# A change to a kernel

A Trainium2 kernel in raw Bass. Each change is traced through the code before it is run; then its result is given, and at the end why.

## The inputs

From the reference program:

~~~python
kernel_name = 'mk_decoder_preln_d1_seqx_r8_0a733c'
~~~

The reference program's inputs, by name, type and shape:

~~~text
x: float32 [32, 64, 512]
ctx_4096: float32 [32, 64, 512]
pos_BxS2: int32 [32, 64]
mask_BxSxS2_ik0: int32 [32, 64, 64]
L0_attn_w_q: float32 [512, 512]
L0_attn_w_k: float32 [512, 512]
L0_attn_w_v: float32 [512, 512]
L0_attn_w_o: float32 [512, 512]
L0_xattn_Wq: float32 [512, 4096]
L0_xattn_Wk: float32 [512, 1024]
L0_xattn_Wv: float32 [512, 1024]
L0_xattn_Wo: float32 [4096, 512]
L0_ffn_gate: float32 [8, 16]
L0_ffn_kernel: float32 [512, 512]
L0_ffn_bias: float32 [512]
L0_ffn_lora_A: float32 [16, 32, 512]
L0_ffn_lora_B: float32 [16, 512, 32]
L0_ffn_lora_A_shared: float32 [32, 512]
L0_ffn_lora_B_shared: float32 [512, 32]
~~~

## The kernel

This version passes the check below. Parts that the changes do not touch are left out, as marked.

~~~python
import numpy as np
import concourse.bass as bass
from concourse import mybir
F32 = mybir.dt.float32
F32R = mybir.dt.float32r
I32 = mybir.dt.int32
ALU = mybir.AluOpType
ACT = mybir.ActivationFunctionType
AX = mybir.AxisListType
P = 128
BATCH, SEQ, HIDDEN = 32, 64, 512
TOKENS = BATCH * SEQ
TILES = TOKENS // P
BLOCK = 512
NB = TOKENS // BLOCK
TPB = BLOCK // P
KC = HIDDEN // P
EPS = 1e-5
H1, D1 = 32, 16
HPG1 = P // D1
G1 = H1 // HPG1
SETS = 2
# ... lines 23 to 28 left out
LB, NLORA, RANK = 8, 16, 32
NPC = P // RANK
NCH = NLORA // NPC
def need(engine, semaphore, value):
    if not isinstance(value, int) or value > 0:
        engine.wait_ge(semaphore, value)
# ... lines 35 to 38 left out
def product3(nc, out, chunks, before=lambda c: None):
# ... lines 40 to 44 left out
        mm = nc.tensor.matmul(out, ll, rh, start=False, stop=(c == last))
# ... lines 46 to 60 left out
    def sb(self, name, shape, dt=F32):
        return self.stack.enter_context(self.nc.sbuf_tensor(self.prefix + name, shape, dt))
    def ps(self, name, shape=(P, 512)):
        return self.stack.enter_context(self.nc.psum_tensor(self.prefix + name, list(shape), F32))
# ... lines 65 to 70 left out
        self.index, self.parts = index, parts
# ... lines 72 to 77 left out
    def finish_vector(self, nc, dve, part=0):
        tiles, first = self.parts[part], self.var_base + self.before(part)
        cols = slice(tiles[0], tiles[-1] + 1)
# ... lines 81 to 88 left out
    def finish_scalar(self, nc, act, part=0):
        cols = slice(self.parts[part][0], self.parts[part][-1] + 1)
# ... lines 91 to 97 left out
        tr = nc.tensor.transpose(out[:, c * P:(c + 1) * P], src[:, c * P:(c + 1) * P], ident[:, :])
# ... lines 99 to 103 left out
class KeysAndValues:
    def __init__(self, nc, m, base, banks, x, norm1, ident, drams, wv1_hi, wv1_lo):
# ... lines 106 to 109 left out
        def sb(name, at, shape, dt=F32):
            return nc.alloc_sbuf_tensor_at("p1_" + name, shape, dt, offset=base + at)
# ... lines 112 to 124 left out
        ps_r, ps_k, ps_v = banks
# ... lines 126 to 136 left out
        part_hi, ready = {w: m.sem(f"p1_part_hi_{w}") for w in "kv"}, {w: m.sem(f"p1_ready_{w}") for w in "kv"}
        c_part, c_ready = m.sem("p1_c_part"), m.sem("p1_c_ready")
        k_done, v_done, k_terms, k_added, v_copied = (m.sem("p1_" + n) for n in ("k_done", "v_done", "k_terms", "k_added", "v_copied"))
        k_stored, v_stored = [m.sem(f"p1_k_stored{i}") for i in range(2)], [m.sem(f"p1_v_stored{i}") for i in range(2)]
        wv1_in, wv1_part, wv1_ready = (m.sem("p1_" + n) for n in ("wv1_in", "wv1_part", "wv1_ready"))
        self.k_stored, self.tables_out, self.v_done, self.c_ready = k_stored, tables_out, v_done, c_ready
# ... lines 143 to 266 left out
        def vector(dve, extra):
# ... lines 268 to 270 left out
            def value_weights_lo(n):
                h, c = n // KC, n % KC
                dve.wait_ge(part_hi["v"], n + 1)
                cols = slice(h * BLOCK, (h + 1) * BLOCK)
                nc.vector.tensor_tensor(w_lo["v"][:, c, cols], raw["v"][:, c, cols], w_hi["v"][:, c, cols], ALU.subtract).then_inc(ready["v"], 1)
            def key_weights_lo(i):
                dve.wait_ge(part_hi["k"], i + 1)
                cols = slice(i * D2, (i + 1) * D2)
                nc.vector.tensor_tensor(w_lo["k"][:, :, cols], raw["k"][:, :, cols], w_hi["k"][:, :, cols], ALU.subtract).then_inc(ready["k"], 1)
# ... lines 280 to 282 left out
            def rotate(b, i):
# ... lines 284 to 288 left out
                rotate_terms(nc, ps_k[i % 2], cos_t[:, ds(b * BLOCK, BLOCK)], sin_t[:, ds(b * BLOCK, BLOCK)], k_out[i % 2], rb[i % 2]).then_inc(k_terms, 1)
            def first():
# ... lines 291 to 315 left out
        def tensor(pe, extra):
            def keys(b, i, before=lambda c: None):
                need(pe, k_terms, b * KVH + i - 1)
                cols = slice(i * D2, (i + 1) * D2)
                product3(nc, ps_k[i % 2][:, :], [(w_hi["k"][:, c, cols], w_lo["k"][:, c, cols], c_hi[b % 2][:, c, :], c_lo[b % 2][:, c, :])
                                                 for c in range(KC)], before).then_inc(k_done, 1)
            def values(b, i):
                need(pe, v_copied, i - TPB + 1 if b == 0 and i < TPB + 2 else b * KVH + i - 1)
                t, h = i % TPB, i // TPB
                tile, cols = slice(t * P, (t + 1) * P), slice(h * BLOCK, (h + 1) * BLOCK)
                product3(nc, values_bank(b, i)[:, :], [(c_hi[b % 2][:, c, tile], c_lo[b % 2][:, c, tile], w_hi["v"][:, c, cols], w_lo["v"][:, c, cols])
                                                 for c in range(KC)]).then_inc(v_done, 1)
            def first_values():
                for c in range(KC):
                    pe.wait_ge(c_ready, c + 1)
                    pe.wait_ge(ready["v"], c + 1)
                    for i in range(TPB):
# ... lines 333 to 336 left out
                        mm = nc.tensor.matmul(out, cl, wh, start=False, stop=(c == KC - 1))
                        if c == KC - 1:
                            mm.then_inc(v_done, 1)
            def first():
# ... lines 341 to 349 left out
                pe.wait_ge(row_in, 16 * TILES)
                for n in range(2 * NB):
                    blk, part = n // 2, n % 2
                    need(pe, row_copied, n - 1)
                    for t in range(TPB):
                        tr = nc.tensor.transpose(ps_r[part][:, t * P:(t + 1) * P], rows(blk * TPB + t)[:, part * D2:(part + 1) * D2], ident[:, :])
                    tr.then_inc(row_turned, 1)
# ... lines 357 to 364 left out
            blocks(first, body)
        self.sync, self.gpsimd, self.scalar, self.vector, self.tensor = sync, gpsimd, scalar, vector, tensor
def self_attention(nc, stack_type, x, norm1, norm2, ident, wv_dram, wq_dram, wk_dram, wo_dram, heads_dram, first_drams):
    with stack_type() as stack:
        m = Memory(nc, stack, "p3_")
# ... lines 370 to 380 stand in the diff
        raw = {w: m.sb(f"raw_{w}", [P, KC, P]) for w in "qk"}
        w_hi = {w: m.sb(f"w{w}_hi", [P, KC, P], F32R) for w in "qk"}
        w_lo = {w: m.sb(f"w{w}_lo", [P, KC, P], F32R) for w in "qk"}
# ... lines 384 to 407 stand in the diff
        part_hi = {w: m.sem(f"part_hi_{w}") for w in "qko"}
        ready = {w: m.sem(f"ready_{w}") for w in "qko"}
        heads_in, zeroed = m.sem("heads_in"), m.sem("zeroed")
        done = {"q": m.sem("q_done"), "k": m.sem("k_done")}
        q_spread, k_spread = m.sem("q_spread"), m.sem("k_spread")
# ... lines 413 to 423 stand in the diff
            return it % NB
        def value_parts(it, r, j):
            g, tiles = group_of(it), slice(block_of(it) * TPB, (block_of(it) + 1) * TPB)
            src = v1[r * SEQ:(r + 1) * SEQ, tiles, g * P:(g + 1) * P].rearrange("p t (c j d) -> p t c j d", j=2, d=D1)
            dst = v_x[it % 2][j * SEQ:(j + 1) * SEQ, :, :, j * D1:(j + 1) * D1].rearrange("p (t r) c d -> p t r c d", r=2)
            return dst[:, :, r, :, :], src[:, :, :, j, :]
        @block.sync
        def _(sp):
            kv.sync(sp)
            sp.dma_start(heads[:, :], heads_dram).then_inc(heads_in, 16)
# ... lines 434 to 440 left out
        def split_hi(act, w, g, after, count):
            need(act, raw_in[w], (g + 1) * 16)
            need(act, after, count)
            dst, src = (wo_hi[:, :], wo_raw[:, :]) if w == "o" else (w_hi[w][:, :, :], raw[w][:, :, :])
            nc.scalar.activation(dst, src, ACT.Copy).then_inc(part_hi[w], 1)
        def split_lo(dve, w, g):
            need(dve, part_hi[w], g + 1)
            if w == "o":
                sub = nc.vector.tensor_tensor(wo_lo[:, :], wo_raw[:, :], wo_hi[:, :], ALU.subtract)
            else:
                sub = nc.vector.tensor_tensor(w_lo[w][:, :, :], raw[w][:, :, :], w_hi[w][:, :, :], ALU.subtract)
            sub.then_inc(ready[w], 1)
        @block.tensor
        def _(pe):
# ... lines 455 to 503 stand in the diff
                need(pe, ready["o"], group_of(it) + 1)
                need(pe, y_added, it * 2 + t // 2)
                product3(nc, ps_y[:, t % 2, :], [(o_hi[:, t * P:(t + 1) * P], o_lo[:, t * P:(t + 1) * P],
                                                  wo_hi[:, :], wo_lo[:, :])]).then_inc(y_done, 1)
            def turn_tile(t):
                need(pe, xn_ready, t + 1)
                need(pe, tile_lo, t - 1)
                for c in range(KC):
                    tr = nc.tensor.transpose(ps_t[t % 2][:, c * P:(c + 1) * P], xn[t % 2][:, c * P:(c + 1) * P], ident[:, :])
                tr.then_inc(transposed, 1)
            def values(t):
# ... lines 515 to 518 left out
                product3(nc, ps_v[t % 2][:, :], [(xt_hi[:, c, tile], xt_lo[:, c, tile], wv_hi[:, c, :], wv_lo[:, c, :])
                                                 for c in range(KC)]).then_inc(v_done, 1)
# ... lines 521 to 525 left out
            for t in range(TILES):
                if 0 < t < TILES - 1:
                    turn_tile(t + 1)
                values(t)
                if t == 8:
                    project("q", 0)
                if t == 9:
                    project("k", 0)
# ... lines 534 to 588 stand in the diff
            def tile_parts_hi(t):
                need(act, transposed, t + 1)
                need(act, kv.wv1_ready, KC)
                nc.scalar.activation(xt_hi[:, :, t * P:(t + 1) * P], ps_t[t % 2].rearrange("p (c n) -> p c n", c=KC), ACT.Copy).then_inc(tile_hi, 1)
            def copy_values(t):
                need(act, v_done, t + 1)
                nc.scalar.activation(v1[:, t, :], ps_v[t % 2][:, :], ACT.Copy).then_inc(v_copied, 1)
            def beside_values(b, i):
                if b == NB - 1 and i == 0:
                    norm1.finish_scalar(nc, act)
                if b == NB - 1 and i == KVH - 1:
                    tile_parts_hi(0)
                    tile_parts_hi(1)
            kv.scalar(act, beside_values)
            for t in range(1, TILES):
                if t > 1:
                    tile_parts_hi(t)
# ... lines 606 to 669 stand in the diff
                need(dve, y_added, it * 2 + pair)
                xs = x[:, first:first + 2, :]
                nc.vector.tensor_tensor(xs, ps_y[:, :, :], xs, ALU.add).then_inc(y_added, 1)
                if group_of(it) == G1 - 1:
                    need(dve, y_added, it * 2 + pair + 1)
                    for t in range(2):
                        norm2.collect(nc, first + t)
            def normalise_tile(t):
                need(dve, transposed, t - 1)
                norm1.apply(nc, xn[t % 2][:, :], t).then_inc(xn_ready, 1)
# ... lines 680 to 689 left out
            kv.vector(dve, beside_values)
            need(dve, kv.tables_out, 16 * 2 * NB)
            need(dve, kv.k_stored[0], 16 * NB * KVH // 2)
            for t in range(TILES):
                if 0 < t < TILES - 1:
                    normalise_tile(t + 1)
# ... lines 696 to 747 stand in the diff
                pool.wait_ge(v_placed, it + 1)
            kv.gpsimd(pool)
            need(pool, kv.v_done, NB * KVH)
            for buffer in v_x:
# ... lines 752 to 764 stand in the diff
        SCALE = 1.0 / float(np.sqrt(np.float32(D2)))
        ITS, H = KVH * NB, HPG2
        PAIR, UT = 2, TPB // 2
        UB = UT * P // SEQ
        SETS = PAIR * UB
        HALVES = 2 * ITS
        base = nc.sbuf_base
# ... lines 772 to 784 left out
        pn = [m.sb(f"pn{i}", [P, SETS, SEQ]) for i in range(2)]
        xn = [pn[i].rearrange("p j k -> p (j k)") for i in range(2)]
        pt_hi, pt_lo = (m.sb(n, [P, UT, H * SEQ], F32R) for n in ("pt_hi", "pt_lo"))
        mx, total, inv = (m.sb(n, [P, SETS]) for n in ("mx", "total", "inv"))
        o_hi, o_lo = (m.sb(n, [P, UT, H, 2, SEQ], F32R) for n in ("o_hi", "o_lo"))
        ps_s, ps_p = m.ps("ps_s"), m.ps("ps_p")
        ps_q, ps_o, ps_y = ([m.ps(f"{n}{i}") for i in range(2)] for n in ("ps_q", "ps_o", "ps_y"))
        ps_t = ps_o
# ... lines 793 to 798 left out
        s_done, s_bound, s_max, s_shifted = m.sem("s_done"), m.sem("s_bound"), m.sem("s_max"), m.sem("s_shifted")
        p_exp, p_sum, p_inv, p_norm, p_turned = (m.sem(n) for n in ("p_exp", "p_sum", "p_inv", "p_norm", "p_turned"))
        pt_part, pt_ready = m.sem("pt_part"), m.sem("pt_ready")
        pv_done, out_hi, out_lo, y_done, y_added = (m.sem(n) for n in ("pv_done", "out_hi", "out_lo", "y_done", "y_added"))
        def projections_over(engine):
            engine.wait_ge(q_done, ITS * H)
            engine.wait_ge(q_terms, ITS * H)
# ... lines 806 to 813 left out
        def _(sp):
# ... lines 815 to 827 left out
            for r in range(2):
                sp.dma_start(bound[r * SEQ:(r + 1) * SEQ, :, :].bitcast(I32), mask_dram).then_inc(mask_in, 16)
# ... lines 830 to 840 left out
        def split_q_hi(act, g, h):
            need(act, raw_in["q"][h % 2], (2 * g + h // 2 + 1) * 16)
            need(act, q_done, (g * NB - 1) * H + h + 1)
            nc.scalar.activation(w_hi["q"][h][:, :], raw["q"][h % 2][:, :], ACT.Copy).then_inc(part_hi["q"], 1)
# ... lines 845 to 847 left out
        def split_o_hi(act, g, h):
            need(act, raw_in["o"][h], (g + 1) * 16)
            need(act, y_done, g * NB * TPB)
            nc.scalar.activation(w_hi["o"][h][:, :], raw["o"][h][:, :], ACT.Copy).then_inc(part_hi["o"], 1)
# ... lines 852 to 855 left out
        def _(pe):
# ... lines 857 to 863 left out
            def scores(n):
# ... lines 865 to 876 left out
                mm.then_inc(s_done, 1)
            def turn(n):
                need(pe, p_norm, n + 1)
                need(pe, pt_ready, n)
                for t in range(UT):
                    for pair in range(PAIR):
                        i = t * PAIR + pair
                        tr = nc.tensor.transpose(ps_p[:, i * P:(i + 1) * P],
                                                 pn[n % 2][:, pair * UB + 2 * t:pair * UB + 2 * t + 2, :].rearrange("p b k -> p (b k)"), ident[:, :])
                tr.then_inc(p_turned, 1)
            def mix(n):
                it, half = n // 2, n % 2
                need(pe, v_ready, it + 1)
                need(pe, pt_ready, n + 1)
                need(pe, out_lo, n)
                for t in range(UT):
                    tile = slice((half * UT + t) * P, (half * UT + t + 1) * P)
                    for i, (v, pt) in enumerate(((v_hi, pt_hi), (v_hi, pt_lo), (v_lo, pt_hi))):
                        for r in range(2):
                            rows = slice(r * SEQ, (r + 1) * SEQ)
                            mm = nc.tensor.matmul(ps_o[r][:, t * H * SEQ:(t + 1) * H * SEQ], v[rows, tile], pt[rows, t, :],
                                                  start=(i == 0), stop=(i == 2))
                mm.then_inc(pv_done, 1)
            def output(n, t):
                if n < 0:
                    return
                need(pe, out_lo, n + 1)
                need(pe, ready["o"], 4 * (n // 2 // NB) + H)
                need(pe, y_added, n * UT + t - 1)
                for h in range(H):
                    oh, ol = (o[:, t, h, :, :].rearrange("p r q -> p (r q)") for o in (o_hi, o_lo))
                    nc.tensor.matmul(ps_y[t][:, :], oh, w_hi["o"][h][:, :], start=(h == 0), stop=False)
                    nc.tensor.matmul(ps_y[t][:, :], oh, w_lo["o"][h][:, :], start=False, stop=False)
                    mm = nc.tensor.matmul(ps_y[t][:, :], ol, w_hi["o"][h][:, :], start=False, stop=(h == H - 1))
                mm.then_inc(y_done, 1)
# ... lines 912 to 980 left out
            def exponentials(n):
                if n >= HALVES:
                    return
                need(act, s_shifted, n + 1)
                need(act, p_norm, n)
                nc.scalar.activation(p[:, :, :], s[:, :, :], ACT.Exp, scale=SCALE).then_inc(p_exp, 1)
# ... lines 987 to 990 left out
            def outputs_hi(n):
                if n < 0:
                    return
                need(act, pv_done, n + 1)
                need(act, y_done, n * UT)
                for r in range(2):
                    nc.scalar.activation(o_hi[:, :, :, r, :], ps_o[r][:, :].rearrange("p (t h q) -> p t h q", t=UT, h=H), ACT.Copy).then_inc(out_hi, 1)
# ... lines 998 to 1066 left out
            def invert(n):
                need(dve, p_exp, n + 1)
                nc.vector.tensor_reduce(total[:, :], p[:, :, :], AX.X, ALU.add).then_inc(p_sum, 1)
                need(dve, p_sum, n + 1)
                need(dve, p_norm, n)
                nc.vector.reciprocal(inv[:, :], total[:, :]).then_inc(p_inv, 1)
# ... lines 1073 to 1083 left out
            def outputs_lo(n):
                if n < 0:
                    return
                for r in range(2):
                    need(dve, out_hi, 2 * n + r + 1)
                    d = nc.vector.tensor_tensor(o_lo[:, :, :, r, :], ps_o[r][:, :].rearrange("p (t h q) -> p t h q", t=UT, h=H),
                                                o_hi[:, :, :, r, :], ALU.subtract)
                d.then_inc(out_lo, 1)
            def add(n, t):
                if n < 0:
                    return
                g, tile = output_of(n)
                need(dve, y_done, n * UT + t + 1)
                nc.vector.tensor_tensor(x[:, tile + t, :], ps_y[t][:, :], x[:, tile + t, :], ALU.add).then_inc(y_added, 1)
                if g == KVH - 1:
                    need(dve, y_added, n * UT + t + 1)
                    norm3.collect(nc, tile + t)
# ... lines 1101 to 1184 left out
            def normalise_p(n):
                need(pool, p_inv, n + 1)
                need(pool, p_turned, n - 1)
                nc.gpsimd.tensor_tensor(pn[n % 2][:, :, :], p[:, :, :], inv[:, :].unsqueeze(2).broadcast_to([P, SETS, SEQ]),
                                        ALU.mult).then_inc(p_norm, 1)
# ... lines 1190 to 1222 left out
class LoraLinear:
    BYTES = 96 * 1024
    def __init__(self, nc, m, base, banks, dead, x, norm3, ident, drams):
        self.nc, self.dead, self.x, self.norm3, self.ident = nc, dead, x, norm3, ident
# ... lines 1227 to 1231 left out
        def sb(name, shape, dt=F32):
            size = 4 * int(np.prod(shape[1:]))
            t = nc.alloc_sbuf_tensor_at("p5_" + name, shape, dt, offset=base + self.used)
            self.used += size
            return t
# ... lines 1237 to 1242 left out
        self.gate, self.eye = sb("gate", [P, NCH, LB]), sb("eye", [P, RANK])
# ... lines 1244 to 1258 left out
        self.ps_a, self.ps_t, self.ps_r, self.ps_y = banks
        self.ps_b = self.ps_a
        self.loads = {n: m.sem("lora_" + n + "_in") for n in ("pick", "la", "lb", "shared", "w")}
        self.zeroed, self.picked, self.w_part, self.w_ready = (m.sem("lora_" + n) for n in ("zeroed", "picked", "w_part", "w_ready"))
# ... lines 1263 to 1268 left out
        self.y_done, self.y_added, self.biased = (m.sem("lora_" + n) for n in ("y_done", "y_added", "biased"))
# ... lines 1270 to 1293 left out
        for part in (*self.b_hi, *self.b_lo):
# ... lines 1295 to 1338 left out
        for part in (self.a_hi, self.a_lo):
            self.nc.vector.memset(part[:, :, :].bitcast(F32), 0.0).then_inc(self.zeroed, 1)
    def picks(self, dve):
        dve.wait_ge(self.loads["pick"], 16 * (NPC + 1))
        for k in range(NCH):
            self.nc.vector.tensor_tensor(self.pick[:, k, :, :], self.gate[:, k, :].unsqueeze(2).broadcast_to([P, LB, RANK]),
                                         self.eye[:, :].unsqueeze(1).broadcast_to([P, LB, RANK]), ALU.mult).then_inc(self.picked, 1)
# ... lines 1346 to 1348 left out
    def shared_parts_lo(self, dve):
        dve.wait_ge(self.zeroed, 6)
# ... lines 1351 to 1379 left out
    def add(self, dve, n):
        for t in self.tiles(n):
            u = t % self.GT
            need(dve, self.y_done, t + 1)
            need(dve, self.biased, t + 1)
            need(dve, self.stored[u], n * 16)
            self.nc.vector.tensor_tensor(self.y[u][:, :], self.ps_y[u][:, :], self.x[:, t, :], ALU.add).then_inc(self.y_added, 1)
    def combine_a(self, pe):
        pe.wait_ge(self.picked, NCH)
        pe.wait_ge(self.loads["la"], 16)
        for c in range(KC):
            need(pe, self.a_copied, c - 1)
            for k in range(NCH):
                mm = self.nc.tensor.matmul(self.ps_a[c % 2][:, 0:LB * RANK], self.la[:, k, c * P:(c + 1) * P],
                                           self.pick[:, k, :, :].rearrange("p b r -> p (b r)"), start=(k == 0), stop=(k == NCH - 1))
            mm.then_inc(self.a_done, 1)
    def combine_b(self, pe):
        pe.wait_ge(self.loads["lb"], 16)
        for half in range(LB // NPC):
            need(pe, self.a_copied, KC - 1 + half)
            for k in range(NCH):
                mm = self.nc.tensor.matmul(self.ps_b[half][:, :], self.pick[:, k, half * NPC:(half + 1) * NPC, :].rearrange("p b r -> p (b r)"),
                                           self.lb[:, k, :], start=(k == 0), stop=(k == NCH - 1))
            mm.then_inc(self.bm_done, 1)
    def turn(self, pe, n):
        for t in self.tiles(n):
            need(pe, self.xn_ready, t + 1)
            need(pe, self.tile_lo, t - 1)
            transpose_chunks(self.nc, self.ps_t[t % self.GT], self.xn[t % self.GT], self.ident).then_inc(self.transposed, 1)
# ... lines 1409 to 1417 left out
    def linear(self, pe, n):
        q = n % 2
        need(pe, self.w_ready, 1)
        for t in self.tiles(n):
# ... lines 1422 to 1433 left out
            self.nc.tensor.matmul(self.ps_y[u][:, :], self.r_lo[:, tile], bh, start=False, stop=True).then_inc(self.y_done, 1)
def decoder_layer(nc, stack_type, x, ctx, pos, mask, wq1, wk1, wv1, wo1, wq2, wk2, wv2, wo2, gate, wf, bias, la, lb, las, lbs,
# ... lines 1436 to 1438 left out
    with stack_type() as stack:
# ... lines 1440 to 1444 left out
        xs, ident = m.sb("x_sb", [P, TILES, HIDDEN]), m.sb("ident", [P, P])
# ... lines 1446 to 1448 left out
        norm1 = Norm(buffers, semaphores, 0, (whole,), 0, 0)
        norm2 = Norm(buffers, semaphores, 1, (whole,), TILES + 1, 1)
        norm3 = Norm(buffers, semaphores, 2, (range(rest), range(rest, TILES)), 2 * (TILES + 1), 2)
        Norm.x = xs
        self_attention(nc, stack_type, xs, norm1, norm2, ident, wv1.rearrange(by_chunk, p=P), wq1.rearrange(by_chunk, p=P),
                       wk1.rearrange(by_chunk, p=P), wo1, heads_c,
                       (x.rearrange(by_tile, p=P), ident_c, pos, table_c, ctx.rearrange(by_chunk, p=P), wk2.rearrange(by_chunk, p=P),
                        wv2.rearrange(by_chunk, p=P), k_scr, v_scr, cos_scr, sin_scr))
        with stack_type() as inner:
            mi = Memory(nc, inner, "b_")
            bound = mi.sb("bound", [P, BATCH, SEQ])
            cross_attention(nc, stack_type, xs, norm2, norm3, bound, ident, mask.rearrange("(b q) k -> q b k", q=SEQ), cos_scr, sin_scr,
                            wq2.rearrange(by_chunk, p=P), wo2, k_scr, v_scr,
                            (gate, eye_c, la.rearrange("(k q) n -> q k n", q=P), lb.rearrange("(k q) n -> q k n", q=P),
                             las.rearrange(by_chunk, p=P), lbs, wf.rearrange(by_chunk, p=P), bias, out.rearrange(by_tile, p=P)))
def rotary_table():
    inv_freq = (np.float32(1.0) / np.power(np.float32(10000.0), np.arange(0, D2, 2, dtype=np.float32) / np.float32(D2))).astype(np.float32)
# ... lines 1466 to 1471 stand in the diff
    from contextlib import ExitStack
    a = {k: np.asarray(v) for k, v in inputs.items()}
    arrays = {
        "x": a["x"].reshape(TOKENS, HIDDEN),
# ... lines 1476 to 1482 stand in the diff
        "la": a["L0_ffn_lora_A"].reshape(NLORA * RANK, HIDDEN),
# ... lines 1484 to 1491 stand in the diff
    nc = bacc.Bacc("TRN2", target_bir_lowering=False, num_devices=1)
    given, args = {}, []
    for name, value in arrays.items():
        value = np.ascontiguousarray(value)
        dt = mybir.dt.uint32 if name == "pos" else mybir.dt.from_np(value.dtype)
        if name == "pos":
            value = value.view(np.uint32)
# ... lines 1499 to 1504 left out
~~~

## The check

Each version is built for the chip and then run in the instruction-level simulator with its race detector on. The run must end, and the outputs must be finite and agree with the reference within bounds. A version can fail by a data race, a semaphore race, a deadlock, NaN or inf, wrong values, a read of memory that it has not written, or a refusal by the build. The simulator fills memory that was never written with NaN and refuses most reads of bytes that still belong to an earlier tile.

## Change 1, to the kernel above

~~~diff
--- before.py
+++ after.py
@@ -370,11 +370,10 @@
         SCALE = 1.0 / float(np.sqrt(np.float32(D1)))
         ITS = G1 * NB
         BB = BLOCK // SEQ
-        UNITS, UB = 2, BB // 2
-        PARTS, PB = 4, BB // 4
-        UNITS_ALL, PARTS_ALL = ITS * UNITS, ITS * PARTS
-        ROWS, SPAN = 2, P // 2
-        COLS, PCOLS = ROWS * UB * SETS, ROWS * PB * SETS
+        ROWS, SPAN = 4, P // 4
+        HALF_ROWS, HALVES = ROWS // 2, 2
+        PARTS, PB = 4, BB // 2
+        COLS = ROWS * BB
         base = nc.sbuf_base
         xt_hi, xt_lo = m.sb("xt_hi", [P, KC, TOKENS], F32R), m.sb("xt_lo", [P, KC, TOKENS], F32R)
         v1 = m.sb("v1", [P, TILES, HIDDEN])
@@ -384,24 +383,26 @@
         wo_raw = m.sb("wo_raw", [P, HIDDEN])
         wo_hi, wo_lo = m.sb("wo_hi", [P, HIDDEN], F32R), m.sb("wo_lo", [P, HIDDEN], F32R)
         q_x = [m.sb(f"q_x{i}", [P, BB, SETS, SEQ]) for i in range(2)]
-        k_x = [m.sb(f"k_x{i}", [P, BB, SETS, SEQ]) for i in range(2)]
+        k_x = [m.sb(f"k_x{i}", [P, BLOCK]) for i in range(2)]
         v_x = [m.sb(f"v_x{i}", [P, BB, HPG1 // 2, 2 * D1]) for i in range(2)]
-        s, p = m.sb("s", [P, COLS, SEQ]), m.sb("p", [P, COLS, SEQ])
-        pn = [m.sb(f"pn{i}", [P, PCOLS, SEQ]) for i in range(2)]
-        pt = [m.sb(f"pt{i}", [P, ROWS * PB, P]) for i in range(2)]
+        s = m.sb("s", [P, ROWS, BB * SEQ])
+        pn = m.sb("pn", [P, HALVES * BB, 2, SEQ])
+        spare = m.sb("spare", [P, 1024])
         assert nc.sbuf_base == base + 154 * 1024
         wv_hi, wv_lo = (m.sb(n, [P, KC, HIDDEN], F32R) for n in ("wv_hi", "wv_lo"))
+        p = nc.alloc_sbuf_tensor_at("p3_p", [P, ROWS, BB * SEQ], F32, offset=base + 154 * 1024)
+        pt = nc.alloc_sbuf_tensor_at("p3_pt", [P, HALVES * BB, P], F32, offset=base + 162 * 1024)
         xn_at = nc.sbuf_base
         o_hi, o_lo = m.sb("o_hi", [P, BLOCK], F32R), m.sb("o_lo", [P, BLOCK], F32R)
         xn = [nc.alloc_sbuf_tensor_at(f"p3_xn{i}", [P, HIDDEN], F32, offset=xn_at + 4 * HIDDEN * i) for i in range(2)]
         assert xn_at == base + 170 * 1024 and nc.sbuf_base == xn_at + 2 * 4 * HIDDEN
         mx, total, inv = (m.sb(n, [P, COLS]) for n in ("mx", "total", "inv"))
-        heads = m.sb("heads", [P, 2 * SETS])
+        heads = m.sb("heads", [P, SETS])
         ps_qk, ps_o = m.ps("ps_qk"), m.ps("ps_o")
-        ps_p = [m.ps(f"ps_p{i}") for i in range(2)]
-        ps_s = m.ps("ps_s", (P, ROWS, UB * SETS * SEQ))
+        ps_s = m.ps("ps_s", (P, ROWS, BB * SEQ))
         ps_y = m.ps("ps_y", (P, 2, HIDDEN))
-        ps_t, ps_v = [ps_y[:, i, :] for i in range(2)], [ps_o, ps_p[0]]
+        ps_t, ps_v = [ps_y[:, i, :] for i in range(2)], [ps_o, ps_qk]
+        ps_p = [ps_qk, ps_o, ps_s[:, 0, :], ps_s[:, 1, :]]
         xn_ready, transposed, tile_hi, tile_lo = (m.sem(n) for n in ("xn_ready", "transposed", "tile_hi", "tile_lo"))
         v_done, v_copied = m.sem("v_done"), m.sem("v_copied")
         raw_in = {w: m.sem(f"raw_in_{w}") for w in "qko"}
@@ -413,11 +414,11 @@
         s_done, s_max, s_shifted = m.sem("s_done"), m.sem("s_max"), m.sem("s_shifted")
         p_exp, p_sum, p_inv, p_norm, p_turned, pt_copied = (m.sem(n) for n in ("p_exp", "p_sum", "p_inv", "p_norm", "p_turned", "pt_copied"))
         v_placed, v_moved, pv_done, out_hi, out_lo, y_done, y_added = (m.sem(n) for n in ("v_placed", "v_moved", "pv_done", "out_hi", "out_lo", "y_done", "y_added"))
-        kv = KeysAndValues(nc, m, base, ([ps_y[:, i, :] for i in range(2)], [ps_s[:, i, :] for i in range(2)], [ps_qk, ps_p[1]]), x, norm1, ident,
+        kv = KeysAndValues(nc, m, base, (ps_t, [ps_s[:, i, :] for i in range(2)], [ps_s[:, i, :] for i in range(2, 4)]), x, norm1, ident,
                            first_drams[:7] + (wv_dram,) + first_drams[7:], wv_hi, wv_lo)
         block = stack.enter_context(nc.Block())
         def projection_bank(w, it):
-            return ps_p[1] if w == "k" and it < 2 else ps_qk
+            return ps_s[:, 2 * it + "qk".index(w), :] if it < 2 else ps_qk
         def group_of(it):
             return it // NB
         def block_of(it):
@@ -455,49 +456,48 @@
             def project(w, it):
                 need(pe, ready[w], group_of(it) + 1)
                 need(pe, tile_lo, min((it + 1) * TPB, TILES))
-                if it < 2:
-                    need(pe, {"q": q_spread, "k": k_spread}[w], it)
-                elif w == "k":
+                if it > 1 and w == "k":
                     need(pe, q_spread, it)
-                else:
-                    need(pe, k_spread, it + 1)
+                    need(pe, v_copied, TILES)
+                elif it > 1:
+                    need(pe, pt_copied, (it - 2) * PARTS + 1)
                 tokens = slice(block_of(it) * BLOCK, (block_of(it) + 1) * BLOCK)
                 product3(nc, projection_bank(w, it)[:, :], [(w_hi[w][:, c, :], w_lo[w][:, c, :], xt_hi[:, c, tokens], xt_lo[:, c, tokens])
                                            for c in range(KC)]).then_inc(done[w], 1)
-            def scores(n):
-                it, first = n // UNITS, n % UNITS * UB
-                need(pe, q_spread, it + 1)
-                need(pe, k_spread, it + 1)
-                need(pe, s_shifted, n)
-                for b in range(UB):
+            def scores(it):
+                need(pe, q_spread, max(it + 1, 2))
+                need(pe, k_spread, max(it + 1, 2))
+                need(pe, s_shifted, it * HALVES)
+                need(pe, pt_copied, (it - 1) * PARTS)
+                for b in range(BB):
                     for r in range(ROWS):
                         rows = slice(r * SPAN, (r + 1) * SPAN)
-                        mm = nc.tensor.matmul(ps_s[:, r, b * SETS * SEQ:(b + 1) * SETS * SEQ],
-                                              q_x[it % 2][rows, first + b, :, :].rearrange("p e q -> p (e q)"),
-                                              k_x[it % 2][rows, first + b, :, :].rearrange("p m k -> p (m k)"), start=True, stop=True)
+                        mm = nc.tensor.matmul(ps_s[:, r, b * SEQ:(b + 1) * SEQ], q_x[it % 2][rows, b, :, :].rearrange("p e q -> p (e q)"),
+                                              k_x[it % 2][rows, b * SEQ:(b + 1) * SEQ], start=True, stop=True)
                 mm.then_inc(s_done, 1)
-            def turn(j):
-                need(pe, p_norm, j + 1)
-                need(pe, pt_copied, j - 1)
-                need(pe, k_spread, 2)
-                need(pe, v_copied, TILES)
-                for i in range(ROWS * PB):
-                    tr = nc.tensor.transpose(ps_p[j % 2][:, i * P:(i + 1) * P], pn[j % 2][:, 2 * i:2 * i + 2, :].rearrange("p m k -> p (m k)"),
-                                             ident[:, :])
-                tr.then_inc(p_turned, 1)
-            def mix(j):
-                it, u = j // PARTS, j % PARTS
-                need(pe, pt_copied, j + 1)
-                if u == 0:
-                    need(pe, v_placed, it + 1)
-                    need(pe, v_moved, it + 1)
-                    need(pe, out_lo, it)
-                for i in range(PB):
-                    b = u * PB + i
+            def turn(it):
+                for u in range(PARTS):
+                    need(pe, p_norm, it * PARTS + u + 1)
+                    if u == 0:
+                        need(pe, k_spread, min(it + 3, ITS))
+                    elif u == 1:
+                        need(pe, out_lo, it)
+                    else:
+                        need(pe, s_shifted, min((it + 1) * HALVES + 1, ITS * HALVES))
+                    for i in range(PB):
+                        tr = nc.tensor.transpose(ps_p[u][:, i * P:(i + 1) * P], pn[:, u * PB + i, :, :].rearrange("p j k -> p (j k)"),
+                                                 ident[:, :])
+                    tr.then_inc(p_turned, 1)
+            def mix(it):
+                need(pe, pt_copied, (it + 1) * PARTS)
+                need(pe, v_placed, it + 1)
+                need(pe, v_moved, it + 1)
+                need(pe, out_lo, it)
+                for b in range(BB):
                     for c in range(HPG1 // 2):
-                        r, e = c // SETS, c % SETS
+                        h, e = c // SETS, c % SETS
                         mm = nc.tensor.matmul(ps_o[c * 2 * D1:(c + 1) * 2 * D1, b * SEQ:(b + 1) * SEQ], v_x[it % 2][:, b, c, :],
-                                              pt[j % 2][:, r * PB + i, e * SEQ:(e + 1) * SEQ], start=True, stop=True)
+                                              pt[:, h * BB + b, e * SEQ:(e + 1) * SEQ], start=True, stop=True)
                 mm.then_inc(pv_done, 1)
             def output(it, t):
                 need(pe, out_lo, it + 1)
@@ -534,55 +534,59 @@
                 if t == 10:
                     project("q", 1)
                 if t == 11:
+                    project("k", 1)
+                if t == 12:
                     scores(0)
-                if t == 12:
-                    project("k", 1)
-                if t == 13:
-                    scores(1)
-            for n in range(UNITS_ALL):
-                it, w = n // UNITS, n % UNITS
-                if n > 0:
-                    mix(2 * n - 2)
-                    mix(2 * n - 1)
-                turn(2 * n)
-                turn(2 * n + 1)
-                if n + 2 < UNITS_ALL:
-                    scores(n + 2)
-                if it + 2 < ITS:
-                    project("kq"[w], it + 2)
-                if it > 0:
-                    output(it - 1, 2 * w)
-                    output(it - 1, 2 * w + 1)
-            mix(PARTS_ALL - 2)
-            mix(PARTS_ALL - 1)
-            for t in range(TPB):
-                output(ITS - 1, t)
+            for it in range(1, ITS + 2):
+                if it < ITS:
+                    scores(it)
+                if it + 1 < ITS:
+                    project("k", it + 1)
+                if it > 1:
+                    output(it - 2, 0)
+                    output(it - 2, 1)
+                if it <= ITS:
+                    turn(it - 1)
+                if it + 1 < ITS:
+                    project("q", it + 1)
+                if it > 1:
+                    output(it - 2, 2)
+                    output(it - 2, 3)
+                if it <= ITS:
+                    mix(it - 1)
         @block.scalar
         def _(act):
             def spread_q(it):
                 need(act, done["q"], it + 1)
-                need(act, s_done, (it - 1) * UNITS)
+                need(act, s_done, it - 1)
                 for e in range(SETS):
                     c = nc.scalar.activation(q_x[it % 2][:, :, e, :], projection_bank("q", it)[:, :].rearrange("p (b q) -> p b q", q=SEQ), ACT.Copy,
                                              scale=heads[:, e:e + 1])
                 c.then_inc(q_spread, 1)
-            def spread_k(it):
+            def copy_k(it):
                 need(act, done["k"], it + 1)
-                need(act, s_done, (it - 1) * UNITS)
-                for j in range(SETS):
-                    c = nc.scalar.activation(k_x[it % 2][:, :, j, :], projection_bank("k", it)[:, :].rearrange("p (b q) -> p b q", q=SEQ), ACT.Copy,
-                                             scale=heads[:, SETS + j:SETS + j + 1])
-                c.then_inc(k_spread, 1)
-            def exponentials(n):
-                need(act, s_shifted, n + 1)
-                need(act, p_norm, n * 2)
-                nc.scalar.activation(p[:, :, :], s[:, :, :], ACT.Exp, scale=SCALE).then_inc(p_exp, 1)
-            def copy_turned(j):
-                need(act, p_turned, j + 1)
-                need(act, pv_done, j - 1)
-                nc.scalar.activation(pt[j % 2].rearrange("p i q -> p (i q)"), ps_p[j % 2][:, :], ACT.Copy).then_inc(pt_copied, 1)
+                need(act, s_done, it - 1)
+                nc.scalar.activation(k_x[it % 2][:, :], projection_bank("k", it)[:, :], ACT.Copy).then_inc(k_spread, 1)
+            def exponentials(it, h):
+                need(act, s_shifted, it * HALVES + h + 1)
+                need(act, p_norm, (it - 1) * PARTS + (h + 1) * HALVES)
+                need(act, v_done, TILES)
+                rows = slice(h * HALF_ROWS, (h + 1) * HALF_ROWS)
+                nc.scalar.activation(p[:, rows, :], s[:, rows, :], ACT.Exp, scale=SCALE).then_inc(p_exp, 1)
+            def copy_turned(it, u):
+                need(act, p_turned, it * PARTS + u + 1)
+                need(act, pv_done, it)
+                nc.scalar.activation(pt[:, u * PB:(u + 1) * PB, :].rearrange("p i q -> p (i q)"), ps_p[u][:, :], ACT.Copy).then_inc(pt_copied, 1)
+            def move_values(it):
+                need(act, pv_done, it - 1)
+                need(act, zeroed, 2)
+                need(act, v_copied, min((it + 1) * TPB, TILES))
+                for r in range(2):
+                    dst, src = value_parts(it, r, 1 - r)
+                    c = nc.scalar.activation(dst, src, ACT.Copy)
+                c.then_inc(v_moved, 1)
             def outputs_hi(it):
-                need(act, pv_done, (it + 1) * PARTS)
+                need(act, pv_done, it + 1)
                 need(act, transposed, TILES)
                 need(act, y_done, it * TPB)
                 nc.scalar.activation(o_hi[:, :], ps_o[:, :], ACT.Copy).then_inc(out_hi, 1)
@@ -606,64 +610,66 @@
                 copy_values(t - 1)
                 if 3 <= t < 6:
                     split_hi(act, "qko"[t - 3], 0, done["q"], 0)
-                if t == 9:
+                if t == 7:
+                    move_values(0)
+                if t == 10:
                     act.wait_ge(heads_in, 16)
                     spread_q(0)
+                    copy_k(0)
                 if t == 11:
-                    spread_k(0)
+                    spread_q(1)
                 if t == 12:
-                    spread_q(1)
-                if t == 14:
-                    exponentials(0)
-                    spread_k(1)
+                    copy_k(1)
             copy_values(TILES - 1)
-            exponentials(1)
-            for n in range(UNITS_ALL):
-                it, w = n // UNITS, n % UNITS
+            exponentials(0, 0)
+            exponentials(0, 1)
+            for it in range(1, ITS + 2):
                 g, b = group_of(it), block_of(it)
-                if w == 0 and it > 0:
-                    outputs_hi(it - 1)
-                copy_turned(2 * n)
-                copy_turned(2 * n + 1)
-                if w == 0 and b == 1 and g > 0:
-                    split_hi(act, "o", g, y_done, (it - 1) * TPB)
-                if n + 2 < UNITS_ALL:
-                    exponentials(n + 2)
-                if it + 2 < ITS:
-                    if w == 0:
-                        spread_k(it + 2)
-                    else:
-                        spread_q(it + 2)
-                if w == 1 and b == NB - 3 and g + 1 < G1:
-                    split_hi(act, "k", g + 1, done["k"], it + 3)
-                if w == 0 and b == NB - 2 and g + 1 < G1:
+                if it > 1:
+                    outputs_hi(it - 2)
+                if b == 2 and 0 < g < G1:
+                    split_hi(act, "o", g, y_done, (it - 2) * TPB)
+                if it < ITS:
+                    move_values(it)
+                if it + 1 < ITS:
+                    copy_k(it + 1)
+                if it < ITS:
+                    exponentials(it, 0)
+                if it <= ITS:
+                    for u in range(3):
+                        copy_turned(it - 1, u)
+                if it < ITS:
+                    exponentials(it, 1)
+                if it <= ITS:
+                    copy_turned(it - 1, 3)
+                if b == NB - 2 and g + 1 < G1:
+                    split_hi(act, "k", g + 1, done["k"], it + 2)
+                if it + 1 < ITS:
+                    spread_q(it + 1)
+                if b == NB - 2 and g + 1 < G1:
                     split_hi(act, "q", g + 1, done["q"], it + 2)
-            outputs_hi(ITS - 1)
         @block.vector
         def _(dve):
-            def shift(n):
-                sc = ps_s.rearrange("p r (j k) -> p (r j) k", k=SEQ)
-                need(dve, s_done, n + 1)
-                nc.vector.tensor_reduce(mx[:, :], sc, AX.X, ALU.max).then_inc(s_max, 1)
+            def half(tensor, h):
+                return tensor[:, h * HALF_ROWS:(h + 1) * HALF_ROWS, :].rearrange("p r (b k) -> p (r b) k", k=SEQ)
+            def shift(it, h):
+                n, cols = it * HALVES + h, slice(h * COLS // HALVES, (h + 1) * COLS // HALVES)
+                need(dve, s_done, it + 1)
+                nc.vector.tensor_reduce(mx[:, cols], half(ps_s, h), AX.X, ALU.max).then_inc(s_max, 1)
                 need(dve, s_max, n + 1)
-                need(dve, p_exp, n)
-                nc.vector.tensor_tensor(s[:, :, :], sc, mx[:, :].unsqueeze(2).broadcast_to([P, COLS, SEQ]),
+                need(dve, p_exp, n - 1)
+                nc.vector.tensor_tensor(half(s, h), half(ps_s, h), mx[:, cols].unsqueeze(2).broadcast_to([P, COLS // HALVES, SEQ]),
                                         ALU.subtract).then_inc(s_shifted, 1)
-            def invert(n):
+            def invert(it, h):
+                n, cols = it * HALVES + h, slice(h * COLS // HALVES, (h + 1) * COLS // HALVES)
                 need(dve, p_exp, n + 1)
-                nc.vector.tensor_reduce(total[:, :], p[:, :, :], AX.X, ALU.add).then_inc(p_sum, 1)
+                nc.vector.tensor_reduce(total[:, cols], half(p, h), AX.X, ALU.add).then_inc(p_sum, 1)
                 need(dve, p_sum, n + 1)
-                need(dve, p_norm, n * 2)
-                nc.vector.reciprocal(inv[:, :], total[:, :]).then_inc(p_inv, 1)
+                need(dve, p_norm, (it - 1) * PARTS + (h + 1) * HALVES)
+                nc.vector.reciprocal(inv[:, cols], total[:, cols]).then_inc(p_inv, 1)
             def outputs_lo(it):
                 need(dve, out_hi, it + 1)
                 nc.vector.tensor_tensor(o_lo[:, :], ps_o[:, :], o_hi[:, :], ALU.subtract).then_inc(out_lo, 1)
-            def move_values(it):
-                need(dve, pv_done, (it - 1) * PARTS)
-                need(dve, v_copied, min((it + 1) * TPB, TILES))
-                for r in range(2):
-                    c = nc.vector.tensor_copy(*value_parts(it, r, 1 - r))
-                c.then_inc(v_moved, 1)
             def add(it, pair):
                 first = block_of(it) * TPB + 2 * pair
                 need(dve, y_done, it * TPB + 2 * pair + 2)
@@ -696,52 +702,45 @@
                 tile_parts_lo(t)
                 if 3 <= t < 6:
                     split_lo(dve, "qko"[t - 3], 0)
-                if t == 6:
-                    dve.wait_ge(zeroed, 2)
-                    move_values(0)
-                if t == 13:
-                    shift(0)
-            shift(1)
-            invert(0)
-            for n in range(UNITS_ALL):
-                it, w = n // UNITS, n % UNITS
+                if t >= TILES - 2:
+                    shift(0, t - TILES + 2)
+            invert(0, 0)
+            invert(0, 1)
+            for it in range(1, ITS + 2):
                 g, b = group_of(it), block_of(it)
-                if w == 0 and it > 1:
-                    add(it - 2, 1)
-                if w == 1 and it > 0:
-                    add(it - 1, 0)
-                if w == 0 and it > 0:
-                    outputs_lo(it - 1)
-                if n + 1 < UNITS_ALL:
-                    invert(n + 1)
-                if w == 0 and b == 1 and g > 0:
+                if it > 2:
+                    add(it - 3, 1)
+                if it > 1:
+                    outputs_lo(it - 2)
+                if b == 2 and 0 < g < G1:
                     split_lo(dve, "o", g)
-                if n + 2 < UNITS_ALL:
-                    shift(n + 2)
-                if w == 1 and it + 1 < ITS:
-                    move_values(it + 1)
-                if w == 1 and b == NB - 3 and g + 1 < G1:
+                if b == NB - 1 and g + 1 < G1:
+                    split_lo(dve, "q", g + 1)
+                if it < ITS:
+                    shift(it, 0)
+                    shift(it, 1)
+                if it > 1:
+                    add(it - 2, 0)
+                if it < ITS:
+                    invert(it, 0)
+                    invert(it, 1)
+                if b == NB - 2 and g + 1 < G1:
                     split_lo(dve, "k", g + 1)
-                if w == 0 and b == NB - 2 and g + 1 < G1:
-                    split_lo(dve, "q", g + 1)
-            add(ITS - 2, 1)
-            outputs_lo(ITS - 1)
-            add(ITS - 1, 0)
             add(ITS - 1, 1)
         @block.gpsimd
         def _(pool):
-            def normalise_p(j):
-                n, h = j // 2, j % 2
-                need(pool, p_inv, n + 1)
-                need(pool, p_turned, j - 1)
-                part = p.rearrange("p (r j) k -> p r j k", r=ROWS)[:, :, h * PB * SETS:(h + 1) * PB * SETS, :]
-                scale = inv.rearrange("p (r j) -> p r j", r=ROWS)[:, :, h * PB * SETS:(h + 1) * PB * SETS]
-                nc.gpsimd.tensor_tensor(pn[j % 2].rearrange("p (r j) k -> p r j k", r=ROWS), part,
-                                        scale.unsqueeze(3).broadcast_to([P, ROWS, PB * SETS, SEQ]), ALU.mult).then_inc(p_norm, 1)
+            def normalise_p(it, u):
+                h, first = u // 2, u % 2 * PB
+                need(pool, p_inv, it * HALVES + h + 1)
+                need(pool, p_turned, (it - 1) * PARTS + u + 1)
+                part = p.rearrange("p r (b k) -> p r b k", k=SEQ)[:, h * HALF_ROWS:(h + 1) * HALF_ROWS, first:first + PB, :]
+                scale = inv.rearrange("p (r b) -> p r b", r=ROWS)[:, h * HALF_ROWS:(h + 1) * HALF_ROWS, first:first + PB]
+                nc.gpsimd.tensor_tensor(pn[:, u * PB:(u + 1) * PB, :, :].rearrange("p b j k -> p j b k"), part,
+                                        scale.unsqueeze(3).broadcast_to([P, HALF_ROWS, PB, SEQ]), ALU.mult).then_inc(p_norm, 1)
             def place_values(it):
-                need(pool, pv_done, (it - 1) * PARTS)
+                need(pool, pv_done, it - 1)
+                need(pool, p_norm, it * PARTS)
                 need(pool, v_copied, min((it + 1) * TPB, TILES))
-                need(pool, p_norm, it * PARTS)
                 for r in range(2):
                     c = nc.gpsimd.tensor_copy(*value_parts(it, r, r))
                 c.then_inc(v_placed, 1)
@@ -752,13 +751,11 @@
                 nc.gpsimd.memset(buffer[:, :, :, :], 0.0).then_inc(zeroed, 1)
             pool.wait_ge(zeroed, 2)
             place_values(0)
-            normalise_p(0)
-            normalise_p(1)
-            for n in range(1, UNITS_ALL):
-                normalise_p(2 * n)
-                normalise_p(2 * n + 1)
-                if n % UNITS == 1 and n // UNITS + 1 < ITS:
-                    place_values(n // UNITS + 1)
+            for it in range(ITS):
+                for u in range(PARTS):
+                    normalise_p(it, u)
+                if it + 1 < ITS:
+                    place_values(it + 1)
 def cross_attention(nc, stack_type, x, norm2, norm3, bound, ident, mask_dram, cos_scr, sin_scr, wq_dram, wo_dram, k_scr, v_scr, linear_drams):
     with stack_type() as stack:
         m = Memory(nc, stack, "p4_")
@@ -1466,6 +1463,8 @@
     angle = np.arange(MAX_POS, dtype=np.float32)[:, None] * inv_freq[None, :]
     cos, sin = np.cos(angle).astype(np.float32), np.sin(angle).astype(np.float32)
     return np.concatenate([cos, cos, sin, -sin], axis=1)
+def by_row_groups(w):
+    return w.reshape(HIDDEN, G1, 2, SETS, 2, D1).transpose(0, 1, 2, 4, 3, 5).reshape(HIDDEN, HIDDEN)
 def kernel(**inputs):
     import concourse.bacc as bacc
     from concourse.bass_utils import run_bass_kernel_spmd
@@ -1476,7 +1475,7 @@
         "ctx": a["ctx_4096"].reshape(TOKENS, HIDDEN).T,
         "pos": a["pos_BxS2"].reshape(TILES, P).T,
         "mask": a["mask_BxSxS2_ik0"].reshape(TOKENS, SEQ),
-        "wq1": a["L0_attn_w_q"].T, "wk1": a["L0_attn_w_k"].T, "wv1": a["L0_attn_w_v"].T, "wo1": a["L0_attn_w_o"].T,
+        "wq1": by_row_groups(a["L0_attn_w_q"].T), "wk1": by_row_groups(a["L0_attn_w_k"].T), "wv1": a["L0_attn_w_v"].T, "wo1": a["L0_attn_w_o"].T,
         "wq2": a["L0_xattn_Wq"], "wk2": a["L0_xattn_Wk"], "wv2": a["L0_xattn_Wv"], "wo2": a["L0_xattn_Wo"],
         "gate": a["L0_ffn_gate"].T.reshape(NCH, NPC, LB).transpose(1, 0, 2),
         "wf": a["L0_ffn_kernel"], "bias": a["L0_ffn_bias"].reshape(1, HIDDEN),
@@ -1484,8 +1483,7 @@
         "lb": a["L0_ffn_lora_B"].transpose(0, 2, 1).reshape(NLORA * RANK, HIDDEN),
         "las": a["L0_ffn_lora_A_shared"].T, "lbs": a["L0_ffn_lora_B_shared"].T,
         "ident_c": np.eye(P, dtype=np.float32),
-        "heads_c": np.repeat(np.tile(np.concatenate([np.repeat(np.eye(SETS, dtype=np.float32), SETS, axis=0),
-                                                     np.tile(np.eye(SETS, dtype=np.float32), (SETS, 1))], axis=1), (2, 1)), D1, axis=0),
+        "heads_c": np.repeat(np.tile(np.eye(SETS, dtype=np.float32), (HPG1 // SETS, 1)), D1, axis=0),
         "eye_c": np.tile(np.eye(RANK, dtype=np.float32), (NPC, 1)),
         "table_c": rotary_table(),
     }
~~~

### Trace

1. Hunks in order.
   - Constants: ROWS 4, SPAN 32, HALVES 2, PARTS 4, PB 4, COLS 32.
   - Buffers: `k_x` becomes [P,512], `s` is 8 KiB, `pn` is one 8 KiB buffer, and `spare` is added. `p` and `pt` are placed at base+154K and base+162K. `heads` becomes [P,2].
   - PSUM: `ps_s` takes four banks and `ps_p` aliases `ps_qk`, `ps_o`, `ps_s[0]` and `ps_s[1]`. `ps_v`, the kv banks and `projection_bank` change.
   - PE: project, scores, turn, mix and the loop order.
   - ACT: `copy_k`, halved exponentials, `copy_turned`, and `move_values` (from DVE).
   - DVE: halved shift and invert. Pool: `normalise_p(it,u)`.
   - Host: `by_row_groups` and `heads_c`.

2. Space. The xt pair takes 64K, v1 32K, the q/k raw, hi and lo weights 12K, and the wo set 6K, giving 114K. Then q_x 8K gives 122K, k_x 4K 126K, v_x 8K 134K, s 8K 142K, pn 8K 150K and spare 4K 154K, so the assert holds. wv_hi and wv_lo end at 170K, which satisfies the `xn_at` assert. The small tensors grow by under 200 bytes, and the norm buffers are left out, so no full total can be formed. PSUM is 1+1+4+2 = 8 banks.

3. Do the head orders agree? `by_row_groups` turns (h,e,j,d) into (h,j,e,d), so row group r = 2h+j holds heads 4h+2e+j. `heads_c` tiles eye(2), so slot parity is e. `q_x` therefore masks one head of 32 rows, and the unmasked `k_x` contributes only that head. `normalise_p` writes `pn` index u*4 = h*8+first with j next. After the transpose, partitions are (j,k) and columns (e,q). `mix` pairs c = h*2+e with `pt[:, h*BB+b, e*SEQ...]`, and `v_x` places head 2c+j on partitions j*64. That gives the right heads, and v and wo keep the natural order.

4. Operand rules. The scores use K=32 at partitions 0, 32, 64 and 96, each r writing its own bank. The Trainium skill's tensor engine page allows row starts 0/32/64/96, and its PSUM page forbids only different row tiles in one bank. Every matmul there is start and stop, so no open group loses its bits. Pool touches SBUF only. ACT in `move_values` reads v1 and writes v_x with 64-partition blocks, four dimensions including the partition.

5. Does `p` or `pt` overwrite live wv parts? `need(act, v_done, TILES)` precedes the exponential. `pt` follows p_turned, which follows p_norm and that exponential. Both regions are dead by then. `o_hi` over `xn` keeps `need(act, transposed, TILES)`.

6. Prologue. The projections q0, k0, q1, k1 use `ps_s` banks 0 to 3 at t=8..11. The kv readers of those banks precede `ready["q"]` on DVE and ACT, both FIFO. `scores(0)` at t=12 waits for q_spread 2 and k_spread 2, so all four projections are read first. Could ACT be stuck? At its t=12 it needs transposed 13 (PE t=11), v_done 12 and done k 2, all issued before PE's wait. ACT then does `copy_k(1)`, and PE continues.

7. `ps_qk`. `project("k",2)` waits for q_spread 2 and v_copied 16, which covers its use as `ps_v[1]`. `turn(0)` u=0 waits for k_spread 3, then `project("q",2)` waits for pt_copied 1. Middle: k(6) waits for q_spread 6, turn(4) waits for k_spread 7, and q(6) waits for pt_copied 17, the first copy of turn(4). Tail: turn(14) waits for k_spread 16, which does not cover spread_q(15). The earlier `scores(15)` on PE waited for q_spread 16, which does. turn(15) follows mix(14), which waited for pt_copied 60.

8. `ps_o` and `ps_s`. Turn u=1 waits for out_lo it, so mix(it-1) has been read by both engines. mix(it) waits for pt_copied (it+1)*4. Turns u=2 and 3 use banks 0 and 1 after s_shifted 2(it+1)+1, exactly half 0 of scores(it+1), while DVE may read banks 2 and 3, which are different banks. scores(it) waits for s_shifted 2it and pt_copied (it-1)*4, covering turn(it-2). turn(15) waits for 32.

9. SBUF reuse.
   - s half h: p_exp n-1 covers exponential n-2.
   - p half h: p_norm (it-1)*4+2(h+1) covers both its Pool readers. DVE's sum precedes them through p_inv.
   - inv has the same count.
   - pn: p_turned (it-1)*4+u+1. pt: pv_done it. q_x and k_x: s_done it-1. v_x: pv_done it-1, and zeroed 2 for the first move.

10. Deadlock, i=1. PE issues scores(1) and k(2), then turn(0). ACT runs copy_k(2) and exp(1,0), which needs s_shifted 3 from DVE and p_norm 2. It then copies u 0..2; PE's u=2 needs s_shifted 3, before any invert(1). exp(1,1) needs p_norm 4 from it=0. invert(1,1) waits for p_exp 4, and nothing in that chain needs invert(1).
    At i=2, output(0,2) waits for y_added 1, and DVE gives `add(0,0)` before invert(2). outputs_hi(1) at i=3 needs y_done 4 from PE's i=2.
    At i=17, output(15,2) needs y_added 31 from add(15,0), and the final add(15,1) completes 32. The cycle never closes.

11. Weights. Split o at i=4g+2 waits for y_done 16g, complete at i=4g+1. Split k at i=4g+2 waits for done k 4g+4, issued that iteration, and is ready before k(4g+4) at i=4g+3. Split q waits for done q 4g+4, and its lo half is at i=4g+3 before PE needs it. The SP load waits are left out.

12. Removed waits. `dve.wait_ge(zeroed, 2)` moved with `move_values` as `need(act, zeroed, 2)`. The old turn waits for v_copied and k_spread 2 are covered by project k(2) and by scores(0).

13. `v_x` moves from 130..138K to 126..134K, over kv buffers whose layout is left out. The memset waits for `kv.v_done`; whether a store still reads 126..130K cannot be seen.

14. Weighing. No printed line gives a fault. The riskiest new access is the transposes into `ps_qk` in the tail, closed by `need(pe, q_spread, max(it + 1, 2))` in scores(15). The remaining risk is the unseen kv overlay, which could give a data race. The forecast is a pass.

Verdict before the run: it passes the check (chance of passing: 83 in 100).

### Result

The version passed the check.

## Why change 1 passed

A near version failed with a data race:

~~~text
PsumBankConflict: PSUM bank conflict (core 0): PE WRITE(p3_ps_qk) and the earlier Activation READ(p3_ps_qk) both use PSUM bank 0, partitions 0-31, and nothing orders them: the earlier instruction is Activation instruction #125 and engine PE is only synchronized with Activation instructions through #121.
Prior Instruction I-4221 : ACT Activation wait:S[p3_s_done]>=1 out=[dt.float32@p3_k_x0_set:[[512, 128], [1, 512]]] in=[dt.float32@p3_ps_qk_set:[[512, 128], [1, 512]], 0, 1, 0] func=ActivationFunctionType.Copy  update:S[p3_k_spread]++1
[cut]
~~~

From that version to this one:

~~~diff
--- before.py
+++ after.py
@@ -480,5 +480,5 @@
                     need(pe, p_norm, it * PARTS + u + 1)
                     if u == 0:
-                        need(pe, k_spread, min(it + 2, ITS))
+                        need(pe, k_spread, min(it + 3, ITS))
                     elif u == 1:
                         need(pe, out_lo, it)
~~~

The place that could most easily break is `ps_qk`. In change 1 it holds both the projections for it >= 2 and the part u = 0 of `turn`. In loop trip `it`, PE issues `project("k", it + 1)` and later `turn(it - 1)`. With j for turn's own argument, the product held there is k(j+2). ACT reads it in `copy_k(j + 2)`, which brings `k_spread` to j+3. The passing line `need(pe, k_spread, min(it + 3, ITS))` demands exactly that count.

The near version asked for `min(it + 2, ITS)`. At j = 0 that is 2, already met by `copy_k(1)`. The message's read is a Copy into `p3_k_x0` with `p3_s_done`>=1, which is `copy_k(2)`. PE was synchronized only through ACT instruction #121, while the read is #125. The writer's instruction is cut; it is likely turn(0)'s first transpose, since `project("q", 2)` still waits for `pt_copied` 1.

At the end, turn(13) and turn(14) both wait for 16. No k product follows k(15), and scores(15) waits for `q_spread` 16 before turn(14).

The deciding rule is the message's: two engines on one PSUM bank and partitions need an order. The Trainium skill's PSUM page gives the same rule per bank and quadrant, as a hardware error. Neither version was run on a chip.

The trace in hindsight. The forecast was right. Step 7 decided it: "`turn(0)` u=0 waits for k_spread 3" is the very count the near version lacked, and its middle trip, turn(4) with 7, recounts correctly. Step 14 put the greatest risk in the tail, which its quoted line does close, but the near version broke over the read of k(2), likely at turn(0), where step 7's k_spread wait is the protection. Steps 2, 11 and 13 rested partly on left-out lines: the norm buffers, the SP load waits and the kv layout. The result settles these for the build and the simulator; a chip was not run.

To carry over. When transposes move into a PSUM bank that projections also use, list the PE writes to that bank in issue order and check that each next write waits for the count reached by the last read, including the product issued just before it in the same trip.
